# A change to a kernel

A Trainium2 kernel in raw Bass. Each change is traced through the code before it is run; then its result is given, and at the end why.

## The inputs

The reference program's inputs, by name, type and shape:

~~~text
L0_attn_x: float32 [1, 2048, 256]
L0_attn_q_a_w: float32 [682, 256]
L0_attn_q_a_ln: float32 [682]
L0_attn_q_b_w: float32 [2048, 682]
L0_attn_kv_a_w: float32 [96, 256]
L0_attn_kv_a_ln: float32 [32]
L0_attn_kv_b_w: float32 [3072, 32]
L0_attn_o_w: float32 [256, 2048]
L0_ffn_gate_w: float32 [256, 32]
L0_ffn_w_gate: float32 [32, 256, 176]
L0_ffn_w_up: float32 [32, 256, 176]
L0_ffn_w_down: float32 [32, 176, 256]
L0_ffn_sw_gate: float32 [256, 352]
L0_ffn_sw_up: float32 [256, 352]
L0_ffn_sw_down: float32 [352, 256]
L0_c: float32 [1, 256]
L0_wmod: float32 [256, 1536]
~~~

## The kernel

This version passes the check below. Parts that the changes do not touch are left out, as marked.

~~~python
from contextlib import ExitStack
import numpy as np
import concourse.bass as bass
from concourse import mybir
F32 = mybir.dt.float32
F32R = mybir.dt.float32r
F16 = mybir.dt.float16
I32 = mybir.dt.int32
U32 = mybir.dt.uint32
ALU = mybir.AluOpType
ACT = mybir.ActivationFunctionType
AX = mybir.AxisListType
ds = bass.ds
P = 128
S = 2048
D = 256
T = S // P
DK = D // P
H = 16
ROPE = 64
HALF = ROPE // 2
C = 32
QK = 128
V = 128
KA = ROPE + C
KR = C + 1
QR = 682
RT = -(-QR // P)
RL = QR - (RT - 1) * P
HC = H * C
QC = 512
E = 32
TOPK = 6
GROUPS = 4
EPG = E // GROUPS
M = 176
MH = M // 2
RW = D + 1 + TOPK
# ... lines 39 to 43 left out
SCALE = float(1.0 / np.sqrt(np.float32(QK)))
STEPS = 32
P_SCALE = 2.0 ** 14
C_SCALE = 16.0
CP = 64
# ... lines 49 to 51 left out
class Chain:
    def __init__(self, engine, semaphore):
        self.engine, self.semaphore, self.before, self.now = engine, semaphore, 0, 0
# ... lines 55 to 58 left out
    def mark(self, instruction):
        instruction.then_inc(self.semaphore, 1)
        self.now += 1
    def settle(self):
        self.engine.wait_ge(self.semaphore, self.before + self.now)
    def enter(self, i, each):
        self.start, self.each = self.before + self.now, each
        self.before, self.now = self.start + i * each, 0
    def leave(self, end, unit=1):
        assert self.now == self.each * unit, (self.now, self.each, unit)
        self.before, self.now = self.start + end * self.each, 0
def program(nc, a, out):
    top = ExitStack()
    with top:
        def sb(stack, name, cols, dt=F32, parts=P):
            return stack.enter_context(nc.sbuf_tensor(name, [parts, cols], dt))
        x = sb(top, "x", T * D)
        ident = sb(top, "ident", P)
        ones = sb(top, "ones", P)
        mod = sb(top, "mod", 6 * D)
        wov = sb(top, "wov", 4 * D)
        cbar = sb(top, "cbar", T * HC)
        sizes = {"gate": DK * E, "lower": P, "limits": E * T, "numbers": 1, "tokens": T, "own": SLOT_TILES, "regions": E}
        routing = [sb(top, name, cols) for name, cols in sizes.items()]
        slots_dram = nc.dram_tensor("expert_rows", [E * S + 4 * P, RW], F32, kind="Internal").ap()
        ranked_dram = nc.dram_tensor("ranked_out", [SLOT_TILES * P + TOPK * S, D], F32, kind="Internal").ap()
        att = ExitStack()
        with att:
            hT = sb(att, "hT", DK * S)
            weff = sb(att, "weff", DK * H * KA)
            c_hi = sb(att, "c_hi", T * CP, F16)
            c_lo = sb(att, "c_lo", T * CP, F16)
            cosq = sb(att, "cosq", 2 * QC)
            sinq = sb(att, "sinq", 2 * QC)
            keys = [sb(att, name, S, F32R) for name in ("kr_hi", "kr_lo", "kc_pair", "kc_one")]
            mods_and_weights(nc, a, x, ident, ones, mod, wov, hT, weff, c_hi, c_lo, cosq, sinq, keys, cbar)
            attention(nc, hT, weff, c_hi, c_lo, cosq, sinq, keys, ident, a, routing, slots_dram, cbar)
        ffn(nc, a, x, ident, mod, wov, cbar, routing, slots_dram, ranked_dram, out)
def mods_and_weights(nc, a, x, ident, ones, mod, wov, hT, weff, c_hi, c_lo, cosq, sinq, keys, cbar):
    st = ExitStack()
# ... lines 99 to 212 stand in the diff
            step(gp.memset(ident[:, :], 0.0))
            step(gp.affine_select(out=ident[:, :], in_=ident[:, :], compare_op=ALU.not_equal, fill=1.0,
                                  base=0, pattern=[[-1, P]], channel_multiplier=1))
# ... lines 216 to 226 stand in the diff
                gp.wait_ge(kraw_ready, q + 1)
                for part in (turned, slice(rest, rest + ROPE)):
                    gp.tensor_copy(kr_hi[part, cols], kraw[turned, :]).then_inc(hi_ready, 1)
                for b in range(2):
                    for tile in (kc_one, kc_pair):
                        gp.tensor_copy(tile[b * ROPE:b * ROPE + C, cols], kraw[kept, :]).then_inc(hi_ready, 1)
                gp.wait_ge(hi_ready, 6 * q + 6)
                for part in (turned, slice(rest, rest + ROPE)):
                    step(gp.tensor_tensor(kr_lo[part, cols], kraw[turned, :], kr_hi[turned, cols].bitcast(F32), ALU.subtract))
                for b in range(2):
                    step(gp.tensor_tensor(kc_pair[b * ROPE + C:b * ROPE + 2 * C, cols], kraw[kept, :],
                                          kc_one[kept, cols].bitcast(F32), ALU.subtract))
# ... lines 239 to 301 stand in the diff
            v.wait_ge(stats_ready, T)
# ... lines 303 to 500 stand in the diff
        def sb(name, cols, dt=F32):
            return st.enter_context(nc.sbuf_tensor(name, [P, cols], dt))
        def pb(name, cols=QC):
            return st.enter_context(nc.psum_tensor(name, [P, cols], F32))
        def sem(name):
            return st.enter_context(nc.semaphore(name))
# ... lines 507 to 521 left out
        zeros = sb("zeros", 4 * RW)
# ... lines 523 to 581 left out
        def _(sp):
            rows = slots_dram.rearrange("(n p r) d -> n p (r d)", p=P, r=4)
            sp.wait_ge(zero_rows, 3)
            with sp.Fori(0, E * S // (4 * P) + 1) as n:
                sp.dma_start(rows[ds(n, 1), :, :].rearrange("a p n -> (a p) n"), zeros[:, :]).then_inc(zeroed, 16)
# ... lines 587 to 592 left out
            sp.wait_ge(zeroed, 16 * (E * S // (4 * P) + 1 + DK + 6))
        @block.gpsimd
        def _(gp):
            gp.memset(prob_scale[:, :], float(np.log(P_SCALE))).then_inc(zero_rows, 1)
# ... lines 597 to 599 left out
            gp.memset(zeros[:, :], 0.0).then_inc(zero_rows, 1)
            with gp.Fori(0, H) as h:
                for s in range(STEPS):
# ... lines 603 to 605 left out
                    gp.tensor_tensor(prob_lo[s % NB][:, :], prob[s % 2][:, :], prob_hi[s % NB][:, :],
                                     ALU.subtract).then_inc(lo_ready, 1)
        @block.scalar
        def _(act):
            w3 = weff[:, :].rearrange("p (k n) -> p k n", k=DK)
            def copy_wq(h):
                wide = wq[:, :].rearrange("p (k n) -> p k n", k=DK)
                act.copy(wide[:, :, 0:ROPE], w3[:, :, ds(h * KA, ROPE)]).then_inc(wq_ready, 1)
                for n in range(2):
                    act.copy(wide[:, :, ROPE + n * C:ROPE + (n + 1) * C],
                             w3[:, :, ds(h * KA + ROPE, C)]).then_inc(wq_ready, 1)
            def head(h, more=True):
                for s in range(STEPS):
# ... lines 619 to 624 left out
                    act.activation(prob_hi[s % NB][:, :], p_s[s % 2][:, :], ACT.Exp, bias=prob_scale[:, :],
                                   scale=SCALE).then_inc(p_ready, 1)
# ... lines 627 to 679 left out
            def turn(half, h, use, bank):
                v.wait_ge(ring_mm, use + 1)
                src = bank[:, :].rearrange("p (b s n) -> p b s n", b=4, s=2)
                r = recip[:, :].rearrange("p (b s n) -> p b s n", b=4, s=2)
                step(v.reciprocal(r, src[:, :, :, C:C + 1]))
                dst = cbar[:, half * 8 * HC:(half + 1) * 8 * HC].rearrange("p (s b n) -> p b s n", s=2, b=4)
                v.tensor_tensor(dst[:, :, :, ds(h * C, C)], src[:, :, :, 0:C], r.to_broadcast([P, 4, 2, C]),
                                ALU.mult).then_inc(ring_used, 1)
                v.wait_ge(ring_used, use + 1 + RING)
# ... lines 689 to 763 left out
            def turn(m, use, bank):
                pe.wait_ge(o_copied, m + 2)
                pe.wait_ge(ring_used, use + 1)
                for b in range(4):
                    last = pe.transpose(bank[:, b * P:(b + 1) * P], att_t[:, b * P:(b + 1) * P], ident[:, :])
                last.then_inc(ring_mm, 1)
# ... lines 770 to 847 left out
def mixture(nc, a, x, ident, mod, wov, cbar, routing, weight, slots_dram, ranked_dram):
    st = ExitStack()
    with st:
        def sb(name, cols, dt=F32, parts=P):
            return st.enter_context(nc.sbuf_tensor(name, [parts, cols], dt))
        def pb(name):
            return st.enter_context(nc.psum_tensor(name, [P, 512], F32))
        def sem(name):
            return st.enter_context(nc.semaphore(name))
        U = 8
# ... lines 858 to 862 left out
        ones = sb("ones2", P)
# ... lines 864 to 867 left out
        mv = sb("mv2", T * 2)
        rstd = sb("rstd2", T)
# ... lines 870 to 893 left out
        spread = sb("spread", 2 * P)
# ... lines 895 to 900 left out
        rows = [sb(f"rows{n}", RW) for n in range(U)]
# ... lines 902 to 910 left out
        bank = [pb(f"bank{n}") for n in range(8)]
        p_ct = p_g = bank[0:2]
        p_y = bank[2:4]
        p_t = p_h = bank[4:6]
# ... lines 915 to 920 left out
        col_mm = sem("col_mm3")
        col_ready = sem("col_ready3")
# ... lines 923 to 926 left out
        var_ready = sem("var_ready3")
        root_ready = sem("root_ready3")
        h_ready = sem("h_ready3")
        t_mm = sem("t_mm3")
# ... lines 931 to 959 left out
        y_mm = sem("y_mm4")
# ... lines 961 to 1034 left out
            def modulate(dst, src, done):
                for k in range(DK):
                    last = act.activation(dst[:, k * P:(k + 1) * P], src[:, k * P:(k + 1) * P], ACT.Identity,
                                          bias=mcol[:, DK + k:DK + k + 1], scale=mcol[:, k:k + 1])
                last.then_inc(done, 1)
# ... lines 1040 to 1310 left out
        def _(pe):
# ... lines 1312 to 1449 left out
            def down(n, u):
# ... lines 1451 to 1455 left out
                last.then_inc(y_mm, 1)
# ... lines 1457 to 1476 left out
def combine(nc, x, weight, ranked_dram, out):
    st = ExitStack()
    with st:
        def sb(name, cols, dt=F32):
            return st.enter_context(nc.sbuf_tensor(name, [P, cols], dt))
        def sem(name):
            return st.enter_context(nc.semaphore(name))
# ... lines 1484 to 1516 left out
def kernel(**inputs):
    import concourse.bacc as bacc
    from concourse.bass_utils import run_bass_kernel_spmd
    given = {n: np.asarray(v) for n, v in inputs.items()}
    f32 = np.float32
    pairs = np.concatenate([np.arange(0, ROPE, 2), np.arange(1, ROPE, 2)])
    qb = given["L0_attn_q_b_w"].reshape(H, QK, QR)
    qb = np.concatenate([qb[:, QK - ROPE:][:, pairs], qb[:, :QK - ROPE]], axis=1)
# ... lines 1525 to 1530 stand in the diff
    angle = (inv[:, None] * np.arange(S, dtype=f32)[None, :]).astype(f32).astype(np.float64)
    cos, sin = np.cos(angle).astype(f32), np.sin(angle).astype(f32)
    sw_gate, sw_up, sw_down = (given[f"L0_ffn_sw_{n}"] for n in ("gate", "up", "down"))
    w_in = np.concatenate([given["L0_ffn_w_gate"], given["L0_ffn_w_up"]], axis=2)
    shared_in = np.stack([np.concatenate([sw_gate[:, i * M:(i + 1) * M], sw_up[:, i * M:(i + 1) * M]], axis=1)
                          for i in range(2)])
    w_in = np.concatenate([w_in, shared_in]).reshape(E + 2, DK, P, 2 * M).transpose(0, 2, 1, 3).reshape(E + 2, P, WIN)
    w_down = np.concatenate([given["L0_ffn_w_down"], sw_down.reshape(2, M, D)])
    w_out = np.zeros((E + 2, P, WOUT), f32)
    w_out[:, :MH] = w_down.reshape(E + 2, 2, MH, D).transpose(0, 2, 1, 3).reshape(E + 2, MH, WOUT)
    arrays = {
# ... lines 1542 to 1554 stand in the diff
        "sin": np.concatenate([sin, -sin]).reshape(ROPE, 2, 2, QC).transpose(2, 0, 1, 3).reshape(P, 2 * QC),
        "gate": given["L0_ffn_gate_w"],
        "experts": np.concatenate([w_in, w_out], axis=2),
        "lower": np.triu(np.ones((P, P), f32), 1),
# ... lines 1559 to 1574 left out
~~~

## The check

Each version is built for the chip and then run in the instruction-level simulator with its race detector on. The run must end, and the outputs must be finite and agree with the reference within bounds. A version can fail by a data race, a semaphore race, a deadlock, NaN or inf, wrong values, a read of memory that it has not written, or a refusal by the build. The simulator fills memory that was never written with NaN and refuses most reads of bytes that still belong to an earlier tile.

## Change 1, to the kernel above

~~~diff
--- before.py
+++ after.py
@@ -99,114 +99,123 @@
     with st:
         def sb(name, cols, dt=F32):
             return st.enter_context(nc.sbuf_tensor(name, [P, cols], dt))
-        def pb(name, banks=1):
-            return st.enter_context(nc.psum_tensor(name, [P, 512 * banks], F32))
+        def pb(name):
+            return st.enter_context(nc.psum_tensor(name, [P, 512], F32))
         def sem(name):
             return st.enter_context(nc.semaphore(name))
+        QUARTERS = T // 4
+        HALVES = 8
+        BUFS = 3
         ccol = sb("ccol", 3 * DK)
         cwide = sb("cwide", DK * P)
+        mscale = sb("mscale", 2 * DK)
         gate_sign = sb("gate_sign", D)
-        wqaT = sb("wqaT", DK * QR)
-        caug = wqaT[:, 0:T * CP]
+        wmod = sb("wmod", DK * 6 * D)
+        turned_nope = wmod[:, 0:4 * 512]
         wqa = sb("wqa", RT * D)
         lnq = sb("lnq", RT)
+        gram = sb("gram", DK * D)
         wkvT = sb("wkvT", DK * KA)
         lnkv = sb("lnkv", C)
-        fold = sb("fold", H * KA)
+        wkz = sb("wkz", H * C)
+        wqb = [sb(f"wqb{n}", RT * D) for n in range(BUFS)]
+        woT = cbar[:, 0:H * D]
         wv = cbar[:, H * D:H * D + H * C]
-        woT = cbar[:, 0:H * D]
-        wqb = sb("wqb", 2 * QR)
-        afold = sb("afold", RT * H * KA)
-        wmod = afold[:, 0:DK * 6 * D]
-        hbuf = sb("hbuf", 2 * D)
-        hTb = sb("hTb", 2 * D)
+        ckv = cbar[:, 5120:5120 + T * KA]
+        wqs = cbar[:, 5120 + T * KA:5120 + T * KA + RT * D]
+        hbuf = sb("hbuf", 4 * D)
         stats = sb("stats", T * 6)
         mv = sb("mv", T * 2)
+        var = sb("var", T)
         rstd = sb("rstd", T)
-        ckv = cbar[:, 5120:5120 + T * KA]
-        junk = sb("junk", 512)
-        ssq = sb("ssq", T * 3)
-        rq = sb("rq", T)
+        junk = sb("junk", T * C)
+        ssq = sb("ssq", T)
         rc = sb("rc", T)
-        tmp16 = sb("tmp16", T * 4)
+        prod = sb("prod", DK * QC)
+        root = sb("root", QC)
         kbuf = sb("kbuf", 4 * P)
-        rot_a = hbuf
-        rot_b = hTb
-        kraw = junk
+        rot_a = sb("rot_a", QC)
+        rot_b = sb("rot_b", QC)
+        kraw = sb("kraw", QC)
+        caug = sb("caug", T * CP)
         kr_hi, kr_lo, kc_pair, kc_one = keys
-        pw = [pb("pw0", 2), pb("pw1", 2)]
-        pt = [pb("pt0"), pb("pt1")]
-        pk = [pb("pk0"), pb("pk1")]
+        p_t = [pb("p_t0"), pb("p_t1")]
+        p_k = pb("p_k")
+        p_m = pb("p_m")
+        p_y = [pb("p_y0"), pb("p_y1")]
+        p_b = [pb("p_b0"), pb("p_b1")]
+        ld_c = sem("ld_c")
         ld_x = sem("ld_x")
         ld_mod = sem("ld_mod")
-        ld_w = sem("ld_w")
-        ld_qb = [sem("ld_qb0"), sem("ld_qb1")]
+        ld_kv = sem("ld_kv")
+        ld_qa = sem("ld_qa")
+        ld_qb = [sem(f"ld_qb{n}") for n in range(BUFS)]
+        ld_rope = sem("ld_rope")
+        ld_wk = sem("ld_wk")
+        ld_ov = sem("ld_ov")
         consts = sem("consts")
+        pool = sem("pool")
+        dve = sem("dve")
         exp_c = sem("exp_c")
-        silu_c = sem("silu_c")
+        silu_ready = sem("silu_ready")
+        wide_ready = sem("wide_ready")
+        col_mm = sem("col_mm")
+        col_ready = sem("col_ready")
         mod_mm = sem("mod_mm")
         mod_used = sem("mod_used")
-        dve = sem("dve")
-        pool = sem("pool")
+        stats_ready = sem("stats_ready")
         var_ready = sem("var_ready")
-        stats_ready = sem("stats_ready")
         rstd_ready = sem("rstd_ready")
+        scaled = sem("scaled")
+        gram_mm = sem("gram_mm")
+        gram_ready = sem("gram_ready")
         h_ready = sem("h_ready")
-        ht_mm = sem("ht_mm")
+        t_mm = sem("t_mm")
         ht_ready = sem("ht_ready")
         kv_mm = sem("kv_mm")
         kv_ready = sem("kv_ready")
         squares_ready = sem("squares_ready")
-        sums_ready = sem("sums_ready")
-        roots_ready = sem("roots_ready")
+        mean_ready = sem("mean_ready")
+        rc_root = sem("rc_root")
+        y_mm = sem("y_mm")
+        prod_ready = sem("prod_ready")
+        sum_mm = sem("sum_mm")
+        sum_ready = sem("sum_ready")
+        sum_root = sem("sum_root")
+        b_mm = sem("b_mm")
+        b_used = sem("b_used")
         k_ready = sem("k_ready")
         k_mm = sem("k_mm")
         k_used = sem("k_used")
         kraw_ready = sem("kraw_ready")
         hi_ready = sem("hi_ready")
         keys_ready = sem("keys_ready")
-        diag_ready = sem("diag_ready")
-        rq_mm = sem("rq_mm")
-        rq_used = sem("rq_used")
-        fold_ready = sem("fold_ready")
-        a_mm = sem("a_mm")
-        a_used = sem("a_used")
-        w_mm = sem("w_mm")
-        w_used = sem("w_used")
+        lat_mm = sem("lat_mm")
         ov_mm = sem("ov_mm")
         ov_used = sem("ov_used")
         block = st.enter_context(nc.Block())
-        NLW = 9
         @block.sync
         def _(sp):
-            sp.sem_inc(a_mm, 2)
-            sp.dma_start(ccol[:, 0:DK], a["c"]).then_inc(ld_mod, 16)
+            sp.dma_start(ccol[:, 0:DK], a["c"]).then_inc(ld_c, 16)
             sp.dma_start(x[:, :].rearrange("p (t d) -> p t d", t=T),
                          a["x"].rearrange("(t p) d -> p t d", p=P)).then_inc(ld_x, 16)
-            sp.dma_start(wmod.rearrange("p (k n) -> p k n", k=DK),
+            sp.dma_start(wmod[:, :].rearrange("p (k n) -> p k n", k=DK),
                          a["wmod"].rearrange("(k p) n -> p k n", p=P)).then_inc(ld_mod, 16)
-            sp.dma_start(wqaT[:, :].rearrange("p (k n) -> p k n", k=DK),
-                         a["wqaT"].rearrange("(k p) n -> p k n", p=P)).then_inc(ld_w, 16)
+            sp.dma_start(wqa[:, :], a["wqa"]).then_inc(ld_qa, 16)
+            sp.dma_start(lnq[:, :], a["lnq"]).then_inc(ld_qa, 16)
             sp.dma_start(wkvT[:, :].rearrange("p (k n) -> p k n", k=DK),
-                         a["wkvT"].rearrange("(k p) n -> p k n", p=P)).then_inc(ld_w, 16)
-            sp.dma_start(lnkv[:, :], a["lnkv"]).then_inc(ld_w, 16)
-            sp.dma_start(cosq[:, :], a["cos"]).then_inc(ld_w, 16)
-            sp.dma_start(sinq[:, :], a["sin"]).then_inc(ld_w, 16)
-            sp.dma_start(wqa[:, 0:(RT - 1) * D].rearrange("p (k n) -> p k n", n=D),
-                         a["wqa"][0:(RT - 1) * P, :].rearrange("(k p) n -> p k n", p=P)).then_inc(ld_w, 16)
-            sp.dma_start(wqa[0:RL, (RT - 1) * D:RT * D], a["wqa"][(RT - 1) * P:QR, :]).then_inc(ld_w, 16)
-            sp.dma_start(lnq[:, :], a["lnq"]).then_inc(ld_w, 16)
-            sp.dma_start(woT, a["woT"]).then_inc(ld_w, 16)
-            sp.dma_start(wv, a["wv"]).then_inc(fold_ready, 16)
-            sp.wait_ge(consts, 4)
-            sp.dma_start(fold[ROPE:P, :].rearrange("p (h n) -> p h n", h=H)[:, :, ROPE:KA],
-                         a["wk"].rearrange("p (h n) -> p h n", h=H)).then_inc(fold_ready, 16)
-            with sp.Fori(0, H // 2) as trip_no:
-                h = trip_no * 2
-                for u in range(2):
-                    sp.wait_ge(a_mm, h + u + 1)
-                    sp.dma_start(wqb[:, u * QR:(u + 1) * QR],
-                                 a["wqb"][:, ds((h + u) * QR, QR)]).then_inc(ld_qb[u], 16)
+                         a["wkvT"].rearrange("(k p) n -> p k n", p=P)).then_inc(ld_kv, 16)
+            sp.dma_start(lnkv[:, :], a["lnkv"]).then_inc(ld_kv, 16)
+            for g in range(BUFS):
+                sp.dma_start(wqb[g][:, :], a["wqb"][g, :, :]).then_inc(ld_qb[g], 16)
+            sp.dma_start(cosq[:, :], a["cos"]).then_inc(ld_rope, 16)
+            sp.dma_start(sinq[:, :], a["sin"]).then_inc(ld_rope, 16)
+            sp.dma_start(wkz[:, :], a["wk"]).then_inc(ld_wk, 16)
+            sp.dma_start(woT, a["woT"]).then_inc(ld_ov, 16)
+            sp.dma_start(wv, a["wv"]).then_inc(ld_ov, 16)
+            for g in range(BUFS, HALVES):
+                sp.wait_ge(b_mm, g - BUFS + 1)
+                sp.dma_start(wqb[g % BUFS][:, :], a["wqb"][g, :, :]).then_inc(ld_qb[g % BUFS], 16)
         @block.gpsimd
         def _(gp):
             step = Chain(gp, pool)
@@ -216,11 +225,10 @@
             step(gp.memset(ones[:, :], 1.0))
             for c in range(2):
                 step(gp.memset(kc_one[c * ROPE + C:c * ROPE + KR, :].bitcast(F32), 1.0))
-            step(gp.memset(fold[:, :], 0.0))
-            step(gp.tensor_copy(fold[0:ROPE, :].rearrange("p (h n) -> p h n", h=H)[:, :, 0:ROPE],
-                                ident[0:ROPE, 0:ROPE].rearrange("p (h n) -> p h n", h=1).to_broadcast([ROPE, H, ROPE])))
-            gp.sem_inc(consts, 4)
-            for q in range(T // 4):
+            step(gp.memset(kbuf[:, :], 0.0))
+            step(gp.memset(caug[:, :], 0.0))
+            gp.memset(caug[:, :].rearrange("p (t n) -> p t n", t=T)[:, :, C:C + 1], 1.0).then_inc(consts, 1)
+            for q in range(QUARTERS):
                 base, rest = q % 2 * ROPE, (1 - q % 2) * ROPE
                 cols = slice(q * QC, (q + 1) * QC)
                 turned, kept = slice(base, base + ROPE), slice(rest, rest + C)
@@ -239,63 +247,63 @@
                 gp.sem_inc(keys_ready, 1)
         @block.scalar
         def _(act):
-            act.wait_ge(ld_mod, 32)
+            w4 = weff[:, :].rearrange("p (k h n) -> p k h n", k=DK, n=KA)
+            act.wait_ge(ld_c, 16)
             act.activation(ccol[:, DK:2 * DK], ccol[:, 0:DK], ACT.Exp, scale=-1.0).then_inc(exp_c, 1)
+            act.wait_ge(ld_qa, 32)
+            for r in range(RT):
+                act.activation(wqs[:, r * D:(r + 1) * D], wqa[:, r * D:(r + 1) * D], ACT.Copy,
+                               scale=lnq[:, r:r + 1]).then_inc(scaled, 1)
             act.wait_ge(var_ready, 1)
-            act.activation(rstd[:, :], tmp16[:, 0:T], ACT.Sqrt).then_inc(rstd_ready, 1)
-            def keep_turned(n, u):
-                act.wait_ge(ht_mm, n + 3)
-                act.wait_ge(kv_mm, n + 1)
-                act.copy(hTb[:, u * D:(u + 1) * D], pt[u][:, 0:D]).then_inc(ht_ready, 1)
-                act.copy(hT[:, :].rearrange("p (k s) -> p k s", k=DK)[:, :, ds(n * P, P)],
-                         pt[u][:, 0:D].rearrange("p (k s) -> p k s", k=DK)).then_inc(ht_ready, 1)
-            def squares(n, u):
-                act.wait_ge(kv_mm, n + 3)
-                for c in range(2):
-                    act.activation(pw[u][:, c * 512:c * 512 + 341], pw[u][:, c * 512:c * 512 + 341], ACT.Square,
-                                   accum_out=ssq[:, ds(n * 3 + c, 1)])
-                act.wait_ge(kv_ready, n + 3)
-                act.activation(junk[:, ds(n * C, C)], ckv[:, ds(n * KA + ROPE, C)], ACT.Square,
-                               accum_out=ssq[:, ds(n * 3 + 2, 1)]).then_inc(squares_ready, 1)
-            keep_turned(0, 0)
-            with act.Fori(0, T // 2 - 1) as trip_no:
-                t = trip_no * 2
-                for u in range(2):
-                    keep_turned(t + u + 1, 1 - u)
-                    squares(t + u, u)
-            keep_turned(T - 1, 1)
-            for u in range(2):
-                squares(T - 2 + u, u)
-            act.wait_ge(sums_ready, 2)
-            act.activation(rq[:, :], tmp16[:, 0:T], ACT.Sqrt).then_inc(roots_ready, 1)
-            act.activation(rc[:, :], tmp16[:, T:2 * T], ACT.Sqrt).then_inc(roots_ready, 1)
-            with act.Fori(0, H // 2) as trip_no:
-                h = trip_no * 2
-                for u in range(2):
-                    act.wait_ge(a_mm, h + u + 3)
-                    for r in range(RT):
-                        n = P if r < RT - 1 else RL
-                        src = pw[u][0:n, (r // 3) * 512 + (r % 3) * KA:(r // 3) * 512 + (r % 3 + 1) * KA]
-                        last = act.activation(afold[0:n, ds((h + u) * KA + r * H * KA, KA)], src, ACT.Copy,
-                                              scale=lnq[0:n, r:r + 1])
-                    last.then_inc(a_used, 1)
-            for c in range(3):
+            act.activation(rstd[:, :], var[:, :], ACT.Sqrt).then_inc(rstd_ready, 1)
+            act.wait_ge(gram_mm, 1)
+            act.copy(gram[:, :], p_b[0][:, :]).then_inc(gram_ready, 1)
+            def modulate(t):
+                act.wait_ge(t_mm, t + 1)
                 for k in range(DK):
-                    n = c * DK + k
-                    act.wait_ge(w_mm, n + 1)
-                    act.copy(weff[:, k * H * KA + c * 512:k * H * KA + (c + 1) * 512],
-                             pw[n % 2][:, 0:512]).then_inc(w_used, 1)
+                    last = act.activation(hT[:, k * S + t * P:k * S + (t + 1) * P], p_t[t % 2][:, k * P:(k + 1) * P],
+                                          ACT.Identity, bias=mscale[:, DK + k:DK + k + 1], scale=mscale[:, k:k + 1])
+                last.then_inc(ht_ready, 1)
+            def squares(q):
+                act.wait_ge(kv_ready, q + 1)
+                for t in range(4 * q, 4 * q + 4):
+                    last = act.activation(junk[:, t * C:(t + 1) * C], ckv[:, t * KA + ROPE:(t + 1) * KA], ACT.Square,
+                                          accum_out=ssq[:, t:t + 1])
+                last.then_inc(squares_ready, 1)
+            def keep_half(g):
+                act.wait_ge(b_mm, g + 1)
+                bank = p_b[(g + 1) % 2]
+                if g < HALVES // 2:
+                    act.copy(w4[:, :, 4 * g:4 * g + 4, 0:ROPE],
+                             bank[:, :].rearrange("p (k h n) -> p k h n", k=DK, n=ROPE)).then_inc(b_used, 1)
+                else:
+                    act.copy(turned_nope[:, (g - 4) * 512:(g - 3) * 512], bank[:, :]).then_inc(b_used, 1)
+            act.wait_ge(col_ready, 1)
+            for q in range(QUARTERS):
+                for j in range(4):
+                    modulate(4 * q + j)
+                squares(q)
+                act.wait_ge(mean_ready, q + 1)
+                act.activation(rc[:, 4 * q:4 * q + 4], rc[:, 4 * q:4 * q + 4], ACT.Sqrt).then_inc(rc_root, 1)
+                keep_half(2 * q)
+                act.wait_ge(sum_ready, q + 1)
+                act.activation(root[:, :], root[:, :], ACT.Sqrt).then_inc(sum_root, 1)
+                keep_half(2 * q + 1)
+            for k in range(DK):
+                act.wait_ge(lat_mm, k + 1)
+                act.copy(w4[:, k, :, ROPE:KA], p_y[k][:, :].rearrange("p (h n) -> p h n", n=C))
         @block.vector
         def _(v):
             step = Chain(v, dve)
             v.wait_ge(exp_c, 1)
-            v.wait_ge(consts, 4)
+            v.wait_ge(consts, 1)
             step(v.tensor_scalar(ccol[:, DK:2 * DK], ccol[:, DK:2 * DK], 1.0, None, ALU.add))
             step(v.reciprocal(ccol[:, 2 * DK:3 * DK], ccol[:, DK:2 * DK]))
             step(v.tensor_tensor(ccol[:, 2 * DK:3 * DK], ccol[:, 2 * DK:3 * DK], ccol[:, 0:DK], ALU.mult))
+            v.sem_inc(silu_ready, 1)
             for k in range(DK):
                 v.tensor_scalar(cwide[:, k * P:(k + 1) * P], ones[:, :], ccol[:, 2 * DK + k:2 * DK + k + 1], None,
-                                ALU.mult).then_inc(silu_c, 1)
+                                ALU.mult).then_inc(wide_ready, 1)
             v.wait_ge(ld_x, 16)
             with v.Fori(0, T) as t:
                 v.bn_stats(stats[:, ds(t * 6, 6)], x[:, ds(t * D, D)]).then_inc(stats_ready, 1)
@@ -303,198 +311,224 @@
             for t in range(T):
                 last = v.bn_aggr(mv[:, t * 2:(t + 1) * 2], stats[:, t * 6:(t + 1) * 6])
             step(last)
-            var = mv[:, :].rearrange("p (t n) -> p t n", n=2)[:, :, 1]
-            v.tensor_scalar(tmp16[:, 0:T], var, 1e-5, None, ALU.add).then_inc(var_ready, 1)
-            for c in range(3):
-                v.wait_ge(mod_mm, c + 1)
-                v.tensor_copy(mod[:, c * 512:(c + 1) * 512], pw[c % 2][:, 0:512]).then_inc(mod_used, 1)
-            v.wait_ge(mod_used, 3)
-            for part in (1, 4):
-                step(v.tensor_scalar(mod[:, part * D:(part + 1) * D], mod[:, part * D:(part + 1) * D], 1.0, None,
-                                     ALU.add))
-            for part in (2, 5):
-                g = mod[:, part * D:(part + 1) * D]
-                step(v.tensor_scalar(gate_sign[:, :], g, 0.0, 2.0, ALU.is_ge, ALU.mult))
-                step(v.tensor_scalar(gate_sign[:, :], gate_sign[:, :], -1.0, None, ALU.add))
-                step(v.tensor_tensor(g, g, gate_sign[:, :], ALU.mult))
-                step(v.scalar_tensor_tensor(out=g, in0=g, scalar=0.25, in1=gate_sign[:, :], op0=ALU.max,
-                                            op1=ALU.mult))
+            v.tensor_scalar(var[:, :], mv[:, :].rearrange("p (t n) -> p t n", n=2)[:, :, 1], 1e-5, None,
+                            ALU.add).then_inc(var_ready, 1)
+            v.wait_ge(col_mm, 1)
+            v.tensor_copy(mscale[:, DK:2 * DK], p_m[:, DK:2 * DK])
+            step(v.tensor_scalar(mscale[:, 0:DK], p_m[:, 0:DK], 1.0, None, ALU.add))
+            v.sem_inc(col_ready, 1)
             v.wait_ge(rstd_ready, 1)
             step(v.reciprocal(rstd[:, :], rstd[:, :]))
-            def norm(n, u):
-                hb = hbuf[:, u * D:(u + 1) * D]
-                v.wait_ge(ht_mm, n + 1)
-                step(v.tensor_scalar(hb, x[:, ds(n * D, D)], mv[:, ds(n * 2, 1)], rstd[:, ds(n, 1)],
-                                     ALU.subtract, ALU.mult))
-                step(v.tensor_tensor(hb, hb, mod[:, D:2 * D], ALU.mult))
-                v.tensor_tensor(hb, hb, mod[:, 0:D], ALU.add).then_inc(h_ready, 1)
-            def keep_latent(n, u):
-                v.wait_ge(kv_mm, n + 3)
-                v.tensor_copy(ckv[:, ds(n * KA, KA)], pk[u][:, 0:KA]).then_inc(kv_ready, 1)
-            for u in range(2):
-                norm(u, u)
-            with v.Fori(0, T // 2 - 1) as trip_no:
-                t = trip_no * 2
-                step.enter(t, 2)
-                for u in range(2):
-                    norm(t + u + 2, u)
-                    keep_latent(t + u, u)
-            step.leave(T - 2, 2)
-            for u in range(2):
-                keep_latent(T - 2 + u, u)
-            v.wait_ge(squares_ready, T + 2)
-            s3 = ssq[:, :].rearrange("p (t n) -> p t n", n=3)
-            step(v.tensor_tensor(tmp16[:, 0:T], s3[:, :, 0], s3[:, :, 1], ALU.add))
-            v.tensor_scalar(tmp16[:, 0:T], tmp16[:, 0:T], 1.0 / QR, 1e-6, ALU.mult, ALU.add).then_inc(sums_ready, 1)
-            v.tensor_scalar(tmp16[:, T:2 * T], s3[:, :, 2], 1.0 / C, 1e-6, ALU.mult, ALU.add).then_inc(sums_ready, 1)
-            v.wait_ge(roots_ready, 2)
-            step(v.reciprocal(rq[:, :], rq[:, :]))
-            step(v.reciprocal(rc[:, :], rc[:, :]))
-            v.wait_ge(ld_w, 16 * NLW)
-            v.wait_ge(kv_ready, T + 2)
-            step(v.memset(kbuf[:, :], 0.0))
-            step(v.memset(caug, 0.0))
-            step(v.memset(caug.rearrange("p (t n) -> p t n", t=T)[:, :, C:C + 1], 1.0))
-            for q in range(T // 4):
+            def norm(t):
+                if t >= 4:
+                    v.wait_ge(t_mm, t - 3)
+                v.tensor_scalar(hbuf[:, t % 4 * D:(t % 4 + 1) * D], x[:, t * D:(t + 1) * D], mv[:, t * 2:t * 2 + 1],
+                                rstd[:, t:t + 1], ALU.subtract, ALU.mult).then_inc(h_ready, 1)
+            def keep_mods():
+                for c in range(2):
+                    v.wait_ge(mod_mm, c + 1)
+                    v.tensor_copy(mod[:, (c + 1) * 512:(c + 2) * 512], p_y[c][:, :]).then_inc(mod_used, 1)
+                v.wait_ge(mod_used, 2)
+                step(v.tensor_scalar(mod[:, 4 * D:5 * D], mod[:, 4 * D:5 * D], 1.0, None, ALU.add))
+                for part in (2, 5):
+                    g = mod[:, part * D:(part + 1) * D]
+                    step(v.tensor_scalar(gate_sign[:, :], g, 0.0, 2.0, ALU.is_ge, ALU.mult))
+                    step(v.tensor_scalar(gate_sign[:, :], gate_sign[:, :], -1.0, None, ALU.add))
+                    step(v.tensor_tensor(g, g, gate_sign[:, :], ALU.mult))
+                    step(v.scalar_tensor_tensor(out=g, in0=g, scalar=0.25, in1=gate_sign[:, :], op0=ALU.max,
+                                                op1=ALU.mult))
+            def latents(q):
+                v.wait_ge(kv_mm, q + 1)
+                v.tensor_copy(ckv[:, 4 * q * KA:4 * (q + 1) * KA], p_k[:, 0:4 * KA]).then_inc(kv_ready, 1)
+                v.wait_ge(squares_ready, q + 1)
+                v.tensor_scalar(rc[:, 4 * q:4 * q + 4], ssq[:, 4 * q:4 * q + 4], 1.0 / C, 1e-6, ALU.mult,
+                                ALU.add).then_inc(mean_ready, 1)
+            def products(q):
+                v.wait_ge(y_mm, q + 1)
+                for m in range(DK):
+                    last = v.tensor_tensor(prod[:, m * QC:(m + 1) * QC], p_y[m][:, :],
+                                           hT[:, m * S + q * QC:m * S + (q + 1) * QC], ALU.mult)
+                last.then_inc(prod_ready, 1)
+            def key_rows(q):
+                base, rest = q % 2 * ROPE, (1 - q % 2) * ROPE
+                v.wait_ge(rc_root, q + 1)
+                step(v.reciprocal(rc[:, 4 * q:4 * q + 4], rc[:, 4 * q:4 * q + 4]))
+                v.wait_ge(kv_ready, q + 1)
+                v.wait_ge(ld_kv, 32)
+                if q:
+                    v.wait_ge(k_mm, q)
+                for j in range(4):
+                    t = q * 4 + j
+                    kb = kbuf[:, j * P:(j + 1) * P]
+                    latent = ckv[:, t * KA + ROPE:(t + 1) * KA]
+                    v.tensor_copy(kb[:, base:base + ROPE], ckv[:, t * KA:t * KA + ROPE])
+                    v.scalar_tensor_tensor(out=caug[:, t * CP:t * CP + C], in0=latent, scalar=rc[:, t:t + 1], in1=lnkv[:, :],
+                                           op0=ALU.mult, op1=ALU.mult)
+                    last = v.scalar_tensor_tensor(out=kb[:, rest:rest + C], in0=latent, scalar=rc[:, t:t + 1], in1=lnkv[:, :],
+                                                  op0=ALU.mult, op1=ALU.mult)
+                last.then_inc(k_ready, 1)
+            def mean_square(q):
+                v.wait_ge(sum_mm, q + 1)
+                v.tensor_scalar(root[:, :], p_m[:, :], 1.0 / QR, 1e-6, ALU.mult, ALU.add).then_inc(sum_ready, 1)
+            def scale_tokens(q):
+                v.wait_ge(sum_root, q + 1)
+                step(v.reciprocal(root[:, :], root[:, :]))
+                for k in range(DK):
+                    tok = hT[:, k * S + q * QC:k * S + (q + 1) * QC]
+                    last = v.tensor_tensor(tok, tok, root[:, :], ALU.mult)
+                step(last)
+            def turn_keys(q):
                 base, rest = q % 2 * ROPE, (1 - q % 2) * ROPE
                 tok = slice(q // 2 * QC, (q // 2 + 1) * QC)
                 turned = slice(base, base + ROPE)
-                for j in range(4):
-                    t = q * 4 + j
-                    if j == 0:
-                        v.wait_ge(k_used, q + 1)
-                    kb = kbuf[:, j * P:(j + 1) * P]
-                    latent = ckv[:, t * KA + ROPE:(t + 1) * KA]
-                    at_rope, at_rest = base, rest
-                    v.tensor_copy(kb[:, at_rope:at_rope + ROPE], ckv[:, t * KA:t * KA + ROPE]).then_inc(k_ready, 1)
-                    v.scalar_tensor_tensor(out=kb[:, at_rest:at_rest + C], in0=latent, scalar=rc[:, t:t + 1], in1=lnkv[:, :],
-                                           op0=ALU.mult, op1=ALU.mult).then_inc(k_ready, 1)
-                    v.scalar_tensor_tensor(out=caug[:, t * CP:t * CP + C], in0=latent, scalar=rc[:, t:t + 1], in1=lnkv[:, :],
-                                           op0=ALU.mult, op1=ALU.mult).then_inc(k_ready, 1)
+                v.wait_ge(ld_rope, 32)
                 v.wait_ge(k_mm, q + 1)
-                step.mark(v.tensor_tensor(rot_a[turned, :], pk[0][turned, :], cosq[turned, tok], ALU.mult))
+                step.mark(v.tensor_tensor(rot_a[turned, :], p_m[turned, :], cosq[turned, tok], ALU.mult))
                 for dst, from_ in ((base + HALF, base), (base, base + HALF)):
-                    step.mark(v.tensor_tensor(rot_b[dst:dst + HALF, :], pk[0][from_:from_ + HALF, :],
+                    step.mark(v.tensor_tensor(rot_b[dst:dst + HALF, :], p_m[from_:from_ + HALF, :],
                                               sinq[from_:from_ + HALF, tok], ALU.mult))
                 if q:
                     v.wait_ge(keys_ready, q)
-                v.tensor_copy(kraw[rest:rest + C, :], pk[0][rest:rest + C, :]).then_inc(k_used, 1)
-                v.wait_ge(k_used, q + 2)
+                v.tensor_copy(kraw[rest:rest + C, :], p_m[rest:rest + C, :]).then_inc(k_used, 1)
+                v.wait_ge(k_used, q + 1)
                 step.settle()
                 v.tensor_tensor(kraw[turned, :], rot_a[turned, :], rot_b[turned, :], ALU.add).then_inc(kraw_ready, 1)
-            step(v.tensor_scalar(c_hi[:, :], caug, C_SCALE, None, ALU.mult))
-            v.scalar_tensor_tensor(out=c_lo[:, :], in0=caug, scalar=C_SCALE, in1=c_hi[:, :], op0=ALU.mult,
+            for t in range(4):
+                norm(t)
+            keep_mods()
+            for q in range(QUARTERS):
+                latents(q)
+                products(q)
+                key_rows(q)
+                if q + 1 < QUARTERS:
+                    for j in range(4):
+                        norm(4 * q + 4 + j)
+                mean_square(q)
+                scale_tokens(q)
+                turn_keys(q)
+            step(v.tensor_scalar(c_hi[:, :], caug[:, :], C_SCALE, None, ALU.mult))
+            v.scalar_tensor_tensor(out=c_lo[:, :], in0=caug[:, :], scalar=C_SCALE, in1=c_hi[:, :], op0=ALU.mult,
                                    op1=ALU.subtract)
-            diag = (rot_a, rot_b)
-            def spread(g):
-                for j in range(4):
-                    last = v.tensor_scalar(diag[g % 2][:, j * P:(j + 1) * P], ident[:, :],
-                                           rq[:, 4 * g + j:4 * g + j + 1], None, ALU.mult)
-                last.then_inc(diag_ready, 1)
-            for g in range(2):
-                spread(g)
-            for g in range(T // 4):
-                v.wait_ge(rq_mm, g + 1)
-                for k in range(DK):
-                    tok = hT[:, k * S + g * QC:k * S + (g + 1) * QC]
-                    last = v.tensor_tensor(tok, tok, pt[g % 2][:, :], ALU.mult)
-                last.then_inc(rq_used, 1)
-                if g + 2 < T // 4:
-                    spread(g + 2)
             for g in range(4):
                 v.wait_ge(ov_mm, g + 1)
-                v.tensor_tensor(wov[:, g * D:(g + 1) * D], pk[g % 2][:, 0:D], mod[:, 2 * D:3 * D],
+                v.tensor_tensor(wov[:, g * D:(g + 1) * D], p_t[g % 2][:, 0:D], mod[:, 2 * D:3 * D],
                                 ALU.mult).then_inc(ov_used, 1)
         @block.tensor
         def _(pe):
-            pe.wait_ge(silu_c, DK)
-            for c in range(3):
-                if c == 2:
-                    pe.wait_ge(mod_used, 1)
+            def gram_of_a():
+                pe.wait_ge(ld_qa, 32)
+                for m in range(DK):
+                    for r in range(RT):
+                        last = pe.matmul(p_b[0][:, m * D:(m + 1) * D], wqa[:, r * D + m * P:r * D + (m + 1) * P],
+                                         wqa[:, r * D:(r + 1) * D], start=(r == 0), stop=(r == RT - 1),
+                                         skip_group_check=True)
+                last.then_inc(gram_mm, 1)
+            def turn(t):
+                pe.wait_ge(h_ready, t + 1)
+                if t >= 2:
+                    pe.wait_ge(ht_ready, t - 1)
                 for k in range(DK):
-                    last = pe.matmul(pw[c % 2][:, 0:512], cwide[:, k * P:(k + 1) * P],
-                                     wmod[:, k * 6 * D + c * 512:k * 6 * D + (c + 1) * 512],
+                    last = pe.transpose(p_t[t % 2][:, k * P:(k + 1) * P],
+                                        hbuf[:, t % 4 * D + k * P:t % 4 * D + (k + 1) * P], ident[:, :])
+                last.then_inc(t_mm, 1)
+            def keys_and_latents(t):
+                q, j = t // 4, t % 4
+                pe.wait_ge(ht_ready, t + 1)
+                if q and j == 0:
+                    pe.wait_ge(kv_ready, q)
+                for k in range(DK):
+                    last = pe.matmul(p_k[:, j * KA:(j + 1) * KA], hT[:, k * S + t * P:k * S + (t + 1) * P],
+                                     wkvT[:, k * KA:(k + 1) * KA], start=(k == 0), stop=(k == DK - 1),
+                                     skip_group_check=True)
+                if j == 3:
+                    last.then_inc(kv_mm, 1)
+            def quadratic(q):
+                pe.wait_ge(gram_ready, 1)
+                pe.wait_ge(mod_used, 2)
+                if q:
+                    pe.wait_ge(prod_ready, q)
+                for m in range(DK):
+                    for k in range(DK):
+                        last = pe.matmul(p_y[m][:, :], gram[:, k * D + m * P:k * D + (m + 1) * P],
+                                         hT[:, k * S + q * QC:k * S + (q + 1) * QC], start=(k == 0), stop=(k == DK - 1))
+                last.then_inc(y_mm, 1)
+            def sum_products(q):
+                pe.wait_ge(prod_ready, q + 1)
+                if q:
+                    pe.wait_ge(k_used, q)
+                else:
+                    pe.wait_ge(col_ready, 1)
+                for m in range(DK):
+                    last = pe.matmul(p_m[:, :], ones[:, :], prod[:, m * QC:(m + 1) * QC], start=(m == 0), stop=(m == DK - 1))
+                last.then_inc(sum_mm, 1)
+            def turn_key_rows(q):
+                pe.wait_ge(k_ready, q + 1)
+                pe.wait_ge(sum_ready, q + 1)
+                for j in range(4):
+                    last = pe.transpose(p_m[:, j * P:(j + 1) * P], kbuf[:, j * P:(j + 1) * P], ident[:, :])
+                last.then_inc(k_mm, 1)
+            def half_group(g):
+                bank, held = p_b[(g + 1) % 2], wqb[g % BUFS]
+                pe.wait_ge(scaled, RT)
+                pe.wait_ge(ld_qb[g % BUFS], 16 * (g // BUFS + 1))
+                if g == 1:
+                    pe.wait_ge(gram_ready, 1)
+                if g >= 2:
+                    pe.wait_ge(b_used, g - 1)
+                for m in range(2):
+                    for r in range(RT):
+                        rows = slice(r * D + m * P, r * D + (m + 1) * P)
+                        wide = slice(r * D, (r + 1) * D)
+                        left, right = (wqs[:, rows], held[:, wide]) if g < HALVES // 2 else (held[:, rows], wqs[:, wide])
+                        last = pe.matmul(bank[:, m * D:(m + 1) * D], left, right, start=(r == 0), stop=(r == RT - 1),
+                                         skip_group_check=True)
+                last.then_inc(b_mm, 1)
+            pe.wait_ge(silu_ready, 1)
+            pe.wait_ge(ld_mod, 16)
+            for n, part in enumerate((1, 1, 0, 0)):
+                for k in range(DK):
+                    c = k * 6 * D + part * D + n % 2 * P
+                    last = pe.matmul(p_m[:, n:n + 1], wmod[:, c:c + P], ccol[:, 2 * DK + k:2 * DK + k + 1],
+                                     start=(k == 0), stop=(k == DK - 1), skip_group_check=True)
+            last.then_inc(col_mm, 1)
+            pe.wait_ge(wide_ready, DK)
+            for c in range(2):
+                for k in range(DK):
+                    last = pe.matmul(p_y[c][:, :], cwide[:, k * P:(k + 1) * P],
+                                     wmod[:, k * 6 * D + (c + 1) * 512:k * 6 * D + (c + 2) * 512],
                                      start=(k == 0), stop=(k == DK - 1))
                 last.then_inc(mod_mm, 1)
-            pe.wait_ge(mod_used, 3)
-            pe.wait_ge(ld_w, 16 * NLW)
-            for s in (ht_mm, kv_mm, squares_ready, kv_ready):
-                pe.sem_inc(s, 2)
-            def turn(n, u):
-                pe.wait_ge(h_ready, n + 1)
-                for k in range(DK):
-                    last = pe.transpose(pt[u][:, k * P:(k + 1) * P], hbuf[:, u * D + k * P:u * D + (k + 1) * P],
-                                        ident[:, :])
-                last.then_inc(ht_mm, 1)
-            def latents(n, u):
-                pe.wait_ge(ht_ready, 2 * n + 2)
-                pe.wait_ge(squares_ready, n + 1)
-                pe.wait_ge(kv_ready, n + 1)
-                for c in range(2):
-                    for k in range(DK):
-                        pe.matmul(pw[u][:, c * 512:c * 512 + 341], hTb[:, u * D + k * P:u * D + (k + 1) * P],
-                                  wqaT[:, k * QR + c * 341:k * QR + (c + 1) * 341], start=(k == 0), stop=(k == DK - 1))
-                for k in range(DK):
-                    last = pe.matmul(pk[u][:, 0:KA], hTb[:, u * D + k * P:u * D + (k + 1) * P],
-                                     wkvT[:, k * KA:(k + 1) * KA], start=(k == 0), stop=(k == DK - 1))
-                last.then_inc(kv_mm, 1)
-            turn(0, 0)
-            with pe.Fori(0, T // 2 - 1) as trip_no:
-                t = trip_no * 2
-                for u in range(2):
-                    turn(t + u + 1, 1 - u)
-                    latents(t + u, u)
-            turn(T - 1, 1)
-            for u in range(2):
-                latents(T - 2 + u, u)
-            pe.wait_ge(kv_ready, T + 2)
-            pe.wait_ge(squares_ready, T + 2)
-            pe.sem_inc(k_used, 1)
-            pe.sem_inc(a_used, 2)
-            pe.wait_ge(fold_ready, 32)
-            for q in range(T // 4):
-                pe.wait_ge(k_ready, 12 * q + 12)
-                pe.wait_ge(k_used, q + 1)
+            gram_of_a()
+            pe.wait_ge(ld_kv, 32)
+            for q in range(QUARTERS):
                 for j in range(4):
-                    last = pe.transpose(pk[0][:, j * P:(j + 1) * P], kbuf[:, j * P:(j + 1) * P], ident[:, :])
-                last.then_inc(k_mm, 1)
-                for j in range(4):
-                    h, u = q * 4 + j, j % 2
-                    pe.wait_ge(ld_qb[u], 8 * (h - u) + 16)
-                    pe.wait_ge(a_used, h + 1)
-                    for r in range(RT):
-                        n = P if r < RT - 1 else RL
-                        last = pe.matmul(pw[u][0:n, (r // 3) * 512 + (r % 3) * KA:(r // 3) * 512 + (r % 3 + 1) * KA],
-                                         wqb[:, u * QR + r * P:u * QR + r * P + n],
-                                         fold[:, h * KA:(h + 1) * KA], start=(r % 3 == 0), stop=True,
-                                         skip_group_check=True)
-                    last.then_inc(a_mm, 1)
-            pe.wait_ge(a_used, H + 2)
-            for n in range(3 * DK):
-                c, k = n // DK, n % DK
-                if n < T // 4:
-                    pe.wait_ge(diag_ready, n + 1)
-                    if n >= 2:
-                        pe.wait_ge(rq_used, n - 1)
-                    pe.matmul(pt[n % 2][:, :], ones[:, :], (rot_a, rot_b)[n % 2][:, :], start=True,
-                              stop=True).then_inc(rq_mm, 1)
-                if n >= 2:
-                    pe.wait_ge(w_used, n - 1)
-                for r in range(RT):
-                    m = P if r < RT - 1 else RL
-                    last = pe.matmul(pw[n % 2][:, 0:512], wqa[0:m, r * D + k * P:r * D + (k + 1) * P],
-                                     afold[0:m, r * H * KA + c * 512:r * H * KA + (c + 1) * 512],
-                                     start=(r == 0), stop=(r == RT - 1))
-                last.then_inc(w_mm, 1)
-            pe.wait_ge(k_used, T // 4 + 1)
+                    turn(4 * q + j)
+                    if j:
+                        keys_and_latents(4 * q + j - 1)
+                keys_and_latents(4 * q + 3)
+                quadratic(q)
+                half_group(2 * q)
+                sum_products(q)
+                half_group(2 * q + 1)
+                turn_key_rows(q)
+            pe.wait_ge(ld_ov, 32)
+            pe.wait_ge(ht_ready, T)
             for g in range(4):
                 if g >= 2:
                     pe.wait_ge(ov_used, g - 1)
                 for j in range(4):
                     h = 4 * g + j
-                    last = pe.matmul(pk[g % 2][C * j:C * (j + 1), 0:D], wv[:, h * C:(h + 1) * C],
+                    last = pe.matmul(p_t[g % 2][C * j:C * (j + 1), 0:D], wv[:, h * C:(h + 1) * C],
                                      woT[:, h * D:(h + 1) * D], start=True, stop=True)
                 last.then_inc(ov_mm, 1)
+            pe.wait_ge(ld_wk, 16)
+            pe.wait_ge(b_used, HALVES)
+            pe.wait_ge(prod_ready, QUARTERS)
+            for k in range(DK):
+                for n in range(H // 2):
+                    last = pe.matmul(p_y[k][:, n * 2 * C:(n + 1) * 2 * C], turned_nope[:, n * D + k * P:n * D + (k + 1) * P],
+                                     wkz[:, n * 2 * C:(n + 1) * 2 * C], start=True, stop=True, skip_group_check=True)
+                last.then_inc(lat_mm, 1)
 def attention(nc, hT, weff, c_hi, c_lo, cosq, sinq, keys, ident, a, routing, slots_dram, cbar):
     st = ExitStack()
     with st:
@@ -1525,6 +1559,14 @@
     kva = given["L0_attn_kv_a_w"]
     kva = np.concatenate([kva[C:][pairs], kva[:C]], axis=0)
     kvb = given["L0_attn_kv_b_w"].reshape(H, QK - ROPE + V, C)
+    qa = np.zeros((RT * P, D), f32)
+    qa[:QR] = given["L0_attn_q_a_w"]
+    rows = np.zeros((2, H // 4, RT * P, 4 * ROPE), f32)
+    rows[:, :, :QR] = qb.reshape(H // 4, 4, 2, ROPE, QR).transpose(2, 0, 4, 1, 3).reshape(2, H // 4, QR, 4 * ROPE)
+    halves = rows.reshape(8, RT, P, 4 * ROPE).transpose(0, 2, 1, 3).reshape(8, P, RT * 4 * ROPE)
+    wk = np.zeros((2, QK - ROPE, H // 2, 2, C), f32)
+    for n in range(2):
+        wk[n, :, :, n] = kvb[n::2, :QK - ROPE].transpose(1, 0, 2)
     lnq = np.zeros((RT * P,), f32)
     lnq[:QR] = given["L0_attn_q_a_ln"]
     inv = (f32(1.0) / (f32(128000.0) ** (np.arange(0, ROPE, 2, dtype=f32) / f32(ROPE)))).astype(f32)
@@ -1542,13 +1584,12 @@
         "x": given["L0_attn_x"].reshape(S, D),
         "c": given["L0_c"].reshape(DK, P).T,
         "wmod": given["L0_wmod"],
-        "wqaT": given["L0_attn_q_a_w"].T,
-        "wqa": given["L0_attn_q_a_w"],
+        "wqa": qa.reshape(RT, P, D).transpose(1, 0, 2).reshape(P, RT * D),
         "lnq": lnq.reshape(RT, P).T,
-        "wqb": qb.transpose(1, 0, 2).reshape(P, H * QR),
+        "wqb": halves,
         "wkvT": kva.T,
         "lnkv": np.broadcast_to(given["L0_attn_kv_a_ln"], (P, C)),
-        "wk": kvb[:, :QK - ROPE].transpose(1, 0, 2).reshape(QK - ROPE, H * C),
+        "wk": wk.reshape(P, H * C),
         "wv": kvb[:, QK - ROPE:].transpose(1, 0, 2).reshape(V, H * C),
         "woT": given["L0_attn_o_w"].T.reshape(H, V, D).transpose(1, 0, 2).reshape(V, H * D),
         "cos": np.concatenate([cos, cos]).reshape(ROPE, 2, 2, QC).transpose(2, 0, 1, 3).reshape(P, 2 * QC),
~~~

### Trace

1. The diff by hunk.
- Allocation: `pw`, `pt` and `pk` give way to `p_t` x2, `p_k`, `p_m`, `p_y` x2 and `p_b` x2. New SBUF names are `mscale`, `gram`, `wkz`, `wqb` x3, `prod`, `root`, `kraw`, `rot_a`, `rot_b` and `caug`. `wqs` and `ckv` lie in `cbar`, `turned_nope` in `wmod`.
- Sync queue: eight half-group loads rotate over three buffers.
- Pool: zeroes `kbuf` and `caug`; `consts` now reaches 1.
- ACT, Vector and PE: rewritten around a Gram matrix and quarters of tokens.
- Host: `wqa` padded, `wqb` as eight halves, `wk` block diagonal.

2. Space. The old local columns sum to about 18100 floats. The new ones sum to 6+256+4+256+3072+1536+6+512+192+32+512+4608+1024+96+32+16+16+512+16+16+1024+512+512+512+512+512+1024 = 17328. The outer tensors are unchanged, so the total shrinks by roughly 3 KiB. PSUM is 2+1+1+2+2 = 8 banks of 2 KiB, exactly full.

3. Overlays. In `cbar`, `woT` is 0:4096, `wv` 4096:4608, `ckv` 5120:6656 and `wqs` 6656:8192, the last column of `T * HC` = 8192. They are disjoint. `turned_nope` is `wmod[:, 0:2048]`. ACT first writes it at g=4 after `act.wait_ge(b_mm, g + 1)`. Every matmul that reads `wmod` is issued earlier on PE, and the Trainium skill's TensorE page states that matmuls complete in program order. So `b_mm` 5 closes this overwrite.

4. Loads. `ld_c`, `ld_x`, `ld_mod` and `ld_wk` carry one DMA each; `ld_qa`, `ld_kv`, `ld_rope` and `ld_ov` carry two and are waited at 32. For `ld_qb[0]`, g=0,3,6 wait for 16, 32, 48. The load of g=3 follows `sp.wait_ge(b_mm, 1)`, by when PE has passed the 16 wait and finished reading. g=7 uses buffer 1, waits `b_mm` 5, and half 4 was that buffer's last reader. No two DMAs of one buffer are in flight on one semaphore, so the shared-semaphore hazard on the DMA page does not arise.

5. Constants. Is everything written before `consts` 1? The Pool steps go through `Chain`, whose call lines are left out; the final strided memset of `caug` carries the increment. Vector waits for 1, then signals `silu_ready`, `wide_ready` and `h_ready`, so PE sees `ident` and `ones` transitively.

6. Column modulation. `(1, 1, 0, 0)` puts scale chunks in `p_m` columns 0,1 and shift chunks in 2,3. Each `start` clears bits of the bank, not data, and each column is finished first. Vector forms `mscale[:, 0:2]` = scale+1 and `[2:4]` = shift, then `col_ready`. ACT uses `scale=mscale[:, k]`, `bias=mscale[:, DK + k]`: the right halves, with per-partition pointers legal on ACT. `mod[:, 0:512]` is no longer written. Logically parts 0 and 1 serve only this phase; the readers in `ffn` are left out.

7. First trip, deadlock. Vector: `norm(0..3)`, `keep_mods` (needs `mod_mm` 2, before which PE waits on ACT only through Vector and `exp_c`), `latents(0)`. PE: `turn(0)`, `turn(1)`, then `turn(2)` needs `ht_ready` 1. ACT reaches `modulate(0)` after `scaled`, `rstd`, `gram_mm` and `col_ready`, none depending on tokens. `kv_mm` 1 leads to `kv_ready` 1, `squares_ready` 1, `mean_ready` 1, `rc_root` 1. PE runs `quadratic(0)` (`gram_ready` 1, `mod_used` 2), `half_group(0)` and `sum_products(0)` after `prod_ready` 1. Vector gives `k_ready` 1 and `sum_ready` 1; PE `half_group(1)` needs only `gram_ready`, then `k_mm` 1. ACT `keep_half(1)` follows `sum_root` 1. Nothing circles.

8. Middle and last trips. q=1: `turn(4)` needs `h_ready` 5, produced before `mean_square(0)`; `half_group(2)` needs `b_used` 1 and `half_group(3)` needs 2, both from ACT's first quarter. `sum_products(1)` needs `k_used` 1 from `turn_keys(0)`, which waits only for `k_mm` 1. q=3: `norm` is skipped, `half_group(7)` needs `b_used` 6, and `b_used` ends at 8.

9. Bank reuse. `p_m`: sums, Vector read (`sum_ready`), transposes, Vector read (`k_used`), next sums. The two rotation reads precede the `k_used` copy on Vector's FIFO queue, and the following `kraw` sum settles them too. `p_k` reuse waits `kv_ready` q. `p_y` waits `prod_ready` q, and the final latent use waits `prod_ready` 4. `p_b[0]` passes from Gram to g=1 through `gram_ready`. `p_t` passes to the output products only after `ht_ready` T. Is an ACT and Vector meeting possible on one bank? ACT reads `p_t` then Vector reads it only after `ov_mm`; on `p_y`, ACT follows `lat_mm`. Each is ordered.

10. Same-engine read-after-write on Vector, which the VectorE page says DRAIN does not protect. `rc` and `root` reciprocals are stepped; `key_rows` waits `kv_ready` for its own `ckv`. `caug` has no step of its own before the `c_hi` read. Its last write precedes the `k_ready` increment, PE turns that into `k_mm` 4, and `turn_keys(3)` waits for 4. That closes it. `hT` scaling by Vector follows `y_mm`, hence all PE reads of that quarter; ACT writes other columns.

11. Values. Padded `wqa` gives G = A^T A; `p_y[m]` = sum over k of G[k,m]^T h_k; times h, summed by ones, is |Ah|^2 on every partition, divided by `QR`. This matches the removed `ssq` sums, and the ROPE/latent work reads unscaled `hT` earlier on PE.

12. Weights. g<4: bank[:, m*256 + (h,n)] holds the scaled A^T times the rope rows, read as `(k h n)` with four heads: shape [128,2,4,64] both sides. g>=4: partitions are two heads by 64, columns D; pair n = 2(g-4)+m sits at `n * D`, since (g-4)*512+m*256 = 256n. `wk[n, :, :, n]` is block diagonal, so 64 output columns are heads 2n, 2n+1, and eight pairs fill 512. `w4[:, k, :, ROPE:KA]` takes 16 by 32. The host transpose puts rope first, as `qb` is concatenated. Zero rows past 682 meet zero `lnq`.

13. Key rows. q=1 writes `kbuf` columns 64:128 and 0:32; columns 32:64 keep old finite rope data, and the resulting partitions 32:64 are not read. `kraw` reuse waits `keys_ready` q, and `kbuf` reuse `k_mm` q.

14. Weighing. No certain fault emerged. The riskiest new access is the `cbar` and `wmod` overlay together with unsettled `caug`, closed by `v.wait_ge(k_mm, q + 1)` and `act.wait_ge(b_mm, g + 1)`. The remaining risk is an unseen reader of `mod[:, 0:512]` and numeric drift reaching the routing. The forecast is a pass.

Verdict before the run: it passes the check (chance of passing: 83 in 100).

### Result

The version passed the check. It also gave the right result on a Trainium2 chip.

## Why change 1 passed

A near version failed with a data race:

~~~text
PsumBankConflict: PSUM bank conflict (core 0): Activation READ(p_k) and the earlier DVE READ(p_k) both use PSUM bank 2, partitions 0-31, and nothing orders them: the earlier instruction is DVE instruction #57 and engine Activation is only synchronized with DVE instructions through #45.
Prior Instruction I-373 : DVE TensorCopy wait:S[kv_mm]>=1 out=[dt.float32@cbar_set+5120:[[8192, 128], [1, 384]]] in=[dt.float32@p_k_set:[[512, 128], [1, 384]]]  update:S[kv_ready]++1
[cut]
~~~

From that version to this one:

~~~diff
--- before.py
+++ after.py
@@ -266,8 +266,7 @@
                 last.then_inc(ht_ready, 1)
             def squares(q):
-                act.wait_ge(kv_mm, q + 1)
-                for j in range(4):
-                    t = 4 * q + j
-                    last = act.activation(junk[:, t * C:(t + 1) * C], p_k[:, j * KA + ROPE:(j + 1) * KA], ACT.Square,
+                act.wait_ge(kv_ready, q + 1)
+                for t in range(4 * q, 4 * q + 4):
+                    last = act.activation(junk[:, t * C:(t + 1) * C], ckv[:, t * KA + ROPE:(t + 1) * KA], ACT.Square,
                                           accum_out=ssq[:, t:t + 1])
                 last.then_inc(squares_ready, 1)
@@ -438,5 +437,4 @@
                 if q and j == 0:
                     pe.wait_ge(kv_ready, q)
-                    pe.wait_ge(squares_ready, q)
                 for k in range(DK):
                     last = pe.matmul(p_k[:, j * KA:(j + 1) * KA], hT[:, k * S + t * P:k * S + (t + 1) * P],
~~~

The easiest place to break was bank `p_k`. After `kv_mm`, Vector empties it with `v.tensor_copy(ckv[...], p_k[:, 0:4 * KA])`, and ACT needs the latent columns of the same tokens for their squares.

In this version `squares` waits on `kv_ready`, which that copy increments, and reads `ckv` in SBUF. Vector is therefore the only engine that reads `p_k`, and `pe.wait_ge(kv_ready, q)` is enough before PE refills it.

In the near version `act.wait_ge(kv_mm, q + 1)` released ACT on the same matmul increment as Vector, and ACT read `p_k[:, j * KA + ROPE:(j + 1) * KA]`. The message names exactly that pair: an Activation read and the DVE TensorCopy I-373, bank 2, partitions 0-31, unordered. The wait on `squares_ready` in `keys_and_latents` held back only PE's refill; it did not order the two readers.

The deciding rule is in the message and agrees with the Trainium skill's PSUM page: two engines on one bank and quadrant collide, a ScalarE read with a VectorE read included. By that page the near version would likely harm a chip run; that was not run there. This version gave the right result on a chip.

The trace in hindsight. The forecast was right. Step 9 decided it: it asked whether ACT and Vector can meet on one bank, but answered for `p_t` and `p_y` only. It gave `p_k` only its PE reuse wait and never noted that `squares` reads `ckv`.

False words: step 7, "needs only `gram_ready`": `half_group(1)` also waits for `scaled` 6 and `ld_qb[1]` 16. Step 8, "waits only for `k_mm` 1": `ld_rope` 32 comes before it. Step 9, "The two rotation reads": there are three, one into `rot_a` and two into `rot_b`. Step 1's list of new SBUF names leaves out `wmod`, which was a view of `afold`, and `var`; the sum in step 2 does count both. Step 7, "none depending on tokens": `rstd` waits for `var_ready`, which Vector gives after the statistics of all tokens in `x`; it does not depend on the loop over quarters, so the deadlock answer stands.

Steps 5 and 6 touched left-out lines, the `Chain` call and the readers of `mod`. The pass settles step 14's doubts about `mod[:, 0:512]` and drift for this check.

To carry over. When a change gives two engines work on one freshly written PSUM bank, check that one waits for the other and not just for the matmul, two reads included. Taking the second engine's input from the first one's SBUF copy, behind that copy's semaphore, closes it.
